# A change to a kernel

A Trainium2 kernel in raw Bass. Each change is traced through the code before it is run; then its result is given, and at the end why.

## The inputs

From the reference program:

~~~python
kernel_name = 'mk_vit_tower_postln_d1_tok_img512_r4_b3beee'
~~~

The reference program's inputs, by name, type and shape:

~~~text
x: float32 [128, 64, 64, 3]
L0_tok_conv_w: float32 [16, 16, 15, 128]
L0_tok_conv_b: float32 [128]
L0_tok_gamma: float32 [128]
L0_tok_beta: float32 [128]
L0_tok_dense_w: float32 [128, 128]
L0_tok_dense_b: float32 [128]
L0_attn_w_qkv: float32 [384, 128]
L0_attn_w_o: float32 [128, 128]
L0_ffn_Wr: float32 [128, 4]
L0_ffn_br: float32 [4]
L0_ffn_Wgate: float32 [4, 128, 4]
L0_ffn_bgate: float32 [4, 4]
L0_ffn_W1: float32 [16, 128, 512]
L0_ffn_W3: float32 [16, 128, 512]
L0_ffn_W2: float32 [16, 512, 128]
~~~

## The kernel

This version passes the check below. Parts that the changes do not touch are left out, as marked.

~~~python
from contextlib import ExitStack
import concourse.bass as bass
from concourse import mybir
ALU = mybir.AluOpType
# ... lines 5 to 10 stand in the diff
QT = 512
NQ = TOKENS // QT
TPQ = QT // P
IMG = 16
IPQ = QT // IMG
HEADS = 8
DK = D // HEADS
SCALE = DK ** -0.5
G = 4
EPG = 4
E = G * EPG
GR = G + 1
HID = 512
HC = HID // P
# ... lines 25 to 38 stand in the diff
        CONV, TOKM, NORM, H0T, QB, KB, VB, ST = bank
        VT = [NORM, H0T]
# ... lines 41 to 47 stand in the diff
        bet = sb("bet", [P, 1])
        dw = sb("dw", [P, D])
        dbcol = sb("dbcol", [P, 1])
        dbrow = sb("dbrow", [P, D])
        wqkv = sb("wqkv", [P, 3 * D])
        wo = sb("wo", [P, D])
        wr = sb("wr", [P, GR * 4])
# ... lines 55 to 61 stand in the diff
        rstd = sb("rstd", [P, TPQ])
        st6b = sb("st6b", [P, TPQ, 6])
        mvb = sb("mvb", [P, TPQ, 2])
        rstdb = sb("rstdb", [P, TPQ])
        veps = sb("veps", [P, TPQ])
        vepsb = sb("vepsb", [P, TPQ])
        yn = sb("yn", [P, TPQ, D])
        yT = sb("yT", [P, QT])
        h0 = sb("h0", [P, TPQ, D])
        h0T = sb("h0T", [P, QT])
        qT = sb("qT", [P, QT])
        kT = sb("kT", [P, QT])
        vT = sb("vT", [P, QT])
        kblk = sb("kblk", [P, HEADS, QT])
        vblkT = sb("vblkT", [P, HEADS, QT])
# ... lines 77 to 92 stand in the diff
        lsh = sb("lsh", [P, R, 4])
        lex = sb("lex", [P, R, 4])
        lsum = sb("lsum", [P, R])
        lrec = sb("lrec", [P, R])
# ... lines 97 to 104 stand in the diff
        psec = sb("psec", [P, R, 4])
        p1 = sb("p1", [P, R])
        p2 = sb("p2", [P, R])
        cum = sb("cum", [P, R])
        keep2 = sb("keep2", [P, R])
        kept = sb("kept", [P, R, 4])
        mask = sb("mask", [P, R, 4])
        mp = sb("mp", [P, R, 4])
# ... lines 113 to 126 stand in the diff
        zeros = sem("zeros")
        ident_ok = sem("ident_ok")
        pool_c = sem("pool_c")
        wconv_ok = sem("wconv_ok")
        conv_ok = sem("conv_ok")
# ... lines 132 to 157 left out
        exp_ok = sem("exp_ok")
        pn_ok = sem("pn_ok")
        pt_ps = sem("pt_ps")
# ... lines 161 to 166 left out
        x1t_ok = sem("x1t_ok")
        lg_ps = sem("lg_ps")
        lsh_ok = sem("lsh_ok")
# ... lines 170 to 187 stand in the diff
            sp.dma_start(tapsum[:, :, :, :], taps).then_inc(dma_w, 16)
            sp.dma_start(wconv[0:RIM, 6:8, :], wrim).then_inc(dma_w, 16)
            def load_x(q, slot):
                sp.dma_start(xcol[:, slot, 0:6, :], xmain[q]).then_inc(x_in[slot], 16)
                sp.dma_start(xcol[0:RIM, slot, 6:8, :], xrim[q]).then_inc(x_in[slot], 16)
            load_x(0, 0)
            load_x(1, 1)
            def blocks(q):
                sp.wait_ge(zeros, 2)
                sp.wait_ge(k_ok, q + 1)
                sp.wait_ge(st_ps, q)
                for h in range(HEADS):
                    sp.dma_start(kblk[DK * h:DK * (h + 1), h, :],
                                 kT[DK * h:DK * (h + 1), :]).then_inc(kblk_in, 16)
                sp.wait_ge(v_ok, q + 1)
                sp.wait_ge(vt_ps, 8 * q)
                for h in range(HEADS):
                    sp.dma_start(vblkT[DK * h:DK * (h + 1), h, :],
                                 vT[DK * h:DK * (h + 1), :]).then_inc(vblk_in, 16)
            for q in range(NQ):
                if q + 2 < NQ:
# ... lines 209 to 223 stand in the diff
            pool.memset(ident[:, :], 0.0).then_inc(pool_c, 1)
# ... lines 225 to 235 stand in the diff
            def rsqrt(dst, tmp, var, eps):
                pool.tensor_scalar(tmp, var, eps, None, ALU.add).then_inc(pool_s, 1)
                steps[0] += 1
                pool.wait_ge(pool_s, steps[0])
                pool.tensor_tensor(dst, tmp, mhalf[:, :], ALU.pow).then_inc(rstd_ok, 1)
            for q in range(NQ):
                pool.wait_ge(var_ok, 2 * q + 1)
# ... lines 243 to 248 stand in the diff
        @block.scalar
        def _(ac):
            for dst, src in ((convb[:, :], conv_b), (gam[:, :], gamma), (bet[:, :], beta),
                             (dbcol[:, :], dense_b)):
                ac.dma_start(dst, src.rearrange("(p a) -> p a", a=1)).then_inc(dma_c, 16)
            for dst, src in ((dw, dense_w), (wqkv, wqkv_t), (wo, wo_t), (wr, wroute)):
# ... lines 255 to 260 stand in the diff
                if q:
                    ac.wait_ge(ytok_ok, q)
                ac.activation(ycT[:, :], CONV[:, :], ACT.Identity, bias=convb[:, 0:1]).then_inc(yct_ok, 1)
            conv_out(0)
            for q in range(NQ):
# ... lines 266 to 271 left out
                ac.activation(qT[:, :], QB[:, :], ACT.Copy, scale=SCALE).then_inc(q_ok, 1)
# ... lines 273 to 275 left out
                ac.activation(kT[:, :], KB[:, :], ACT.Copy).then_inc(k_ok, 1)
# ... lines 277 to 279 left out
                ac.activation(vT[:, :], VB[:, :], ACT.Copy).then_inc(v_ok, 1)
                if q + 1 < NQ:
                    conv_out(q + 1)
                ac.wait_ge(st_ps, q + 1)
                ac.activation(sT[:, :], ST[:, :], ACT.Copy).then_inc(st_ok, 1)
                for j in range(4):
                    ac.wait_ge(vt_ps, 8 * q + 2 * j + 1)
                    if q and j == 0:
                        ac.wait_ge(ctx_ps, q)
                    ac.activation(vblk[:, 8 * j:8 * j + 4, :], VT[0][:, :].rearrange("p (i d) -> p i d", d=D),
# ... lines 290 to 303 stand in the diff
                ac.wait_ge(up_ps, n + 1)
                ac.activation(act[:, s, :], bank[2 * s][:, :], ACT.Silu).then_inc(act_ok, 1)
            def gut_of(n, s):
# ... lines 307 to 316 stand in the diff
            c = [0]
            def step(inst):
                inst.then_inc(dve_s, 1)
                c[0] += 1
            def settled():
                dve.wait_ge(dve_s, c[0])
            dve.wait_ge(dma_w, 32)
            tp = [tapsum[:, i, :, :] for i in range(5)]
            step(nc.vector.tensor_tensor(wconv[:, 0:6, :], tp[0], tp[1], ALU.add))
            step(nc.vector.tensor_tensor(tp[2], tp[2], tp[3], ALU.add))
            settled()
            step(nc.vector.tensor_tensor(wconv[:, 0:6, :], wconv[:, 0:6, :], tp[4], ALU.add))
# ... lines 329 to 335 stand in the diff
                settled()
                for t in range(TPQ):
                    last = nc.vector.bn_aggr(m[:, t, :], st[:, t, :])
                    if t < TPQ - 1:
                        step(last)
                last.then_inc(var_ok, 1)
            for q in range(NQ):
                dve.wait_ge(ytok_ok, q + 1)
                stats(lambda t: TOKM[:, t * P:(t + 1) * P], st6, mv)
                dve.wait_ge(rstd_ok, 2 * q + 1)
                for t in range(TPQ):
                    last = nc.vector.tensor_scalar(yn[:, t, :], TOKM[:, t * P:(t + 1) * P], mv[:, t, 0:1],
                                                   rstd[:, t:t + 1], ALU.subtract, ALU.mult)
                last.then_inc(yn_ok, 1)
                dve.wait_ge(h0_ps, q + 1)
                nc.vector.tensor_tensor(h0[:, :, :], TOKM[:, :].rearrange("p (t d) -> p t d", d=D),
                                        dbrow[:, :].unsqueeze(1).to_broadcast([P, TPQ, D]),
                                        ALU.add).then_inc(h0_ok, 1)
                dve.wait_ge(sc_ps, q + 1)
                s3 = SC[:, :].rearrange("p (a m) -> p a m", m=IMG)
                step(nc.vector.tensor_reduce(smax[:, :], s3, AX.X, ALU.max))
                settled()
                nc.vector.tensor_tensor(sc[:, :, :], s3,
                                        smax[:, :].unsqueeze(2).to_broadcast([P, TPQ * HEADS, IMG]),
                                        ALU.subtract).then_inc(sh_ok, 1)
                for j in range(4):
                    dve.wait_ge(vt_ps, 8 * q + 2 * j + 2)
                    if q and j == 0:
                        dve.wait_ge(ctx_ps, q)
                    nc.vector.tensor_copy(vblk[:, 8 * j + 4:8 * j + 8, :],
# ... lines 366 to 376 stand in the diff
                step(nc.vector.tensor_tensor(res[:, :, :], ATT[:, :].rearrange("p (t d) -> p t d", d=D),
                                             h0[:, :, :], ALU.add))
                settled()
                stats(lambda t: res[:, t, :], st6b, mvb)
                dve.wait_ge(rstd_ok, 2 * q + 2)
                for t in range(TPQ):
                    last = nc.vector.tensor_scalar(x1[:, q * TPQ + t, :], res[:, t, :], mvb[:, t, 0:1],
                                                   rstdb[:, t:t + 1], ALU.subtract, ALU.mult)
                last.then_inc(x1_ok, 1)
                dve.wait_ge(lg_ps, q + 1)
                lv = LG[:, 0:TPQ * GR * 4].rearrange("p (t c) -> p t c", c=GR * 4)
                step(nc.vector.tensor_tensor(lg[:, :, :].rearrange("p (t g) e -> p t (g e)", g=GR), lv,
# ... lines 389 to 393 left out
                nc.vector.tensor_tensor(lsh[:, :, :], lg[:, :, :], b4(lmax), ALU.subtract).then_inc(lsh_ok, 1)
                dve.wait_ge(lex_ok, q + 1)
                step(nc.vector.tensor_reduce(lsum[:, :], lex[:, :, :], AX.X, ALU.add))
                settled()
                step(nc.vector.reciprocal(lrec[:, :], lsum[:, :]))
                settled()
                step(nc.vector.tensor_tensor(gp[:, :, :], lex[:, :, :], b4(lrec), ALU.mult))
                settled()
                other = gp[:, :, :].unsqueeze(2).to_broadcast([P, R, 4, 4])
                own = gp[:, :, :].unsqueeze(3).to_broadcast([P, R, 4, 4])
                trilb = tril[:, :, :].rearrange("p i j -> p (i j)").unsqueeze(1).to_broadcast([P, R, 16])
                f2 = lambda a: a[:, :, :, :].rearrange("p r i j -> p r (i j)")
                step(nc.vector.tensor_tensor(gt[:, :, :, :], other, own, ALU.is_gt))
# ... lines 407 to 417 stand in the diff
                settled()
                step(nc.vector.tensor_tensor(psec[:, :, :], gp[:, :, :], second[:, :, :], ALU.mult))
                settled()
                step(nc.vector.tensor_reduce(p2[:, :], psec[:, :, :], AX.X, ALU.add))
                settled()
                step(nc.vector.tensor_tensor(cum[:, :], p1[:, :], p2[:, :], ALU.add))
                settled()
                step(nc.vector.tensor_scalar(keep2[:, :], cum[:, :], 0.9, None, ALU.is_le))
                settled()
                step(nc.vector.tensor_tensor(kept[:, :, :], second[:, :, :], b4(keep2), ALU.mult))
                settled()
                step(nc.vector.tensor_tensor(mask[:, :, :], first[:, :, :], kept[:, :, :], ALU.add))
                settled()
                step(nc.vector.tensor_tensor(mp[:, :, :], gp[:, :, :], mask[:, :, :], ALU.mult))
                settled()
                step(nc.vector.tensor_reduce(msum[:, :], mp[:, :, :], AX.X, ALU.add))
                settled()
                step(nc.vector.tensor_scalar(msum[:, :], msum[:, :], 1e-9, None, ALU.add))
                settled()
                step(nc.vector.reciprocal(mrec[:, :], msum[:, :]))
                settled()
                step(nc.vector.tensor_tensor(wn[:, :, :], mp[:, :, :], b4(mrec), ALU.mult))
                settled()
# ... lines 441 to 471 stand in the diff
        def _(pe):
            T = nc.tensor
            pe.wait_ge(wconv_ok, 1)
            pe.wait_ge(ident_ok, 1)
            pe.wait_ge(dma_c, 160)
            def conv(q):
# ... lines 478 to 481 left out
                for ch in range(CH):
                    k = P if ch < 6 else RIM
                    last = T.matmul(CONV[:, :], wconv[0:k, ch, :], xcol[0:k, s, ch, :],
                                    start=(ch == 0), stop=(ch == CH - 1))
                last.then_inc(conv_ok, 1)
            def transposes(dst, src):
                for t in range(TPQ):
                    last = T.transpose(dst[:, t * P:(t + 1) * P], src(t), ident[:, :])
                return last
            tile = lambda a: (lambda t: a[:, t * P:(t + 1) * P])
            heads3 = lambda a: (lambda t: a[:, t * HEADS:(t + 1) * HEADS, :].rearrange("p h m -> p (h m)"))
            of_image = lambda a, i: a[:, :, :].rearrange("p h t -> p (h t)")[:, i:HEADS * QT:IPQ]
            conv(0)
            for q in range(NQ):
# ... lines 496 to 505 left out
                T.matmul(H0T[:, :], dw[:, :], yT[:, :], start=True, stop=True).then_inc(h0t_ps, 1)
                for t in range(TPQ):
                    last = T.matmul(TOKM[:, t * P:(t + 1) * P], yT[:, t * P:(t + 1) * P], dw[:, :],
                                    start=True, stop=True)
                last.then_inc(h0_ps, 1)
# ... lines 511 to 517 stand in the diff
                             stop=True).then_inc(done, 1)
                if q + 1 < NQ:
                    conv(q + 1)
# ... lines 521 to 524 left out
                for i in range(IPQ):
                    last = T.matmul(ST[:, i * IMG:(i + 1) * IMG], of_image(kblk, i),
                                    qT[:, i:QT:IPQ], start=True, stop=True)
                last.then_inc(st_ps, 1)
                def value_fill(f):
                    if f >= 2:
                        pe.wait_ge((vt_act, vt_dve)[f % 2], 4 * q + f // 2)
                    for i in range(4 * f, 4 * f + 4):
                        last = T.transpose(VT[f % 2][:, (i % 4) * D:(i % 4 + 1) * D],
                                           of_image(vblkT, i), ident[:, :])
                    last.then_inc(vt_ps, 1)
# ... lines 536 to 538 left out
                pe.wait_ge(st_ok, q + 1)
                transposes(SC, tile(sT)).then_inc(sc_ps, 1)
                for f in range(2, 8):
# ... lines 542 to 548 stand in the diff
                pe.wait_ge(vt_dve, 4 * q + 4)
                for i in range(IPQ):
                    last = T.matmul(CTX[:, i * IMG:(i + 1) * IMG], vblk[:, i, :],
                                    pT[:, i * IMG:(i + 1) * IMG], start=True, stop=True)
                last.then_inc(ctx_ps, 1)
                pe.wait_ge(ctx_ok, q + 1)
                pe.wait_ge(h0_ok, q + 1)
                for t in range(TPQ):
                    last = T.matmul(ATT[:, t * P:(t + 1) * P], ctxT[:, t * P:(t + 1) * P], wo[:, :],
                                    start=True, stop=True)
                last.then_inc(att_ps, 1)
                pe.wait_ge(x1_ok, q + 1)
# ... lines 561 to 598 stand in the diff
    w = np.asarray(conv_w)
    B = x.shape[0]
    S = 16
    xp = np.zeros((B, 66, 66, 3), x.dtype)
    xp[:, 1:65, 1:65] = x
    main = x.reshape(NQ, IPQ, 4, S, 4, S, 3).transpose(3, 5, 6, 0, 2, 4, 1).reshape(6, P, NQ, QT)
    main = np.ascontiguousarray(main.transpose(2, 1, 0, 3))
    cols = np.stack([xp[:, 1:65, 0:64:S], xp[:, 1:65, 17:66:S]])
    cols = cols.reshape(2, NQ, IPQ, 4, S, 4, 3).transpose(0, 4, 6, 1, 3, 5, 2).reshape(RIM, NQ, QT)
    rows = np.stack([xp[:, 0:64:S, 1:65], xp[:, 17:66:S, 1:65]])
    rows = rows.reshape(2, NQ, IPQ, 4, 4, S, 3).transpose(0, 5, 6, 1, 3, 4, 2).reshape(RIM, NQ, QT)
# ... lines 610 to 621 left out
def kernel(**inputs):
    import numpy as np
    import concourse.bacc as bacc
    from concourse.bass_utils import run_bass_kernel_spmd
    g = {k: np.asarray(v) for k, v in inputs.items()}
    main, rim, taps, wrim = host_layout(g["x"], g["L0_tok_conv_w"])
    wroute = np.concatenate([g["L0_ffn_Wr"], g["L0_ffn_Wgate"].transpose(1, 0, 2).reshape(D, 16)], axis=1)
    broute = np.concatenate([g["L0_ffn_br"], g["L0_ffn_bgate"].reshape(16)])
    arrays = {
        "xmain": main, "xrim": rim, "taps": taps, "wrim": wrim,
        "conv_b": g["L0_tok_conv_b"], "gamma": g["L0_tok_gamma"], "beta": g["L0_tok_beta"],
# ... lines 633 to 645 stand in the diff
    got = r.results[0]["out"]
    got = got.transpose(1, 0, 2).reshape(NQ, IMG, IPQ, D).transpose(0, 2, 1, 3)
    return np.ascontiguousarray(got).reshape(NQ * IPQ, IMG, D)
~~~

## The check

Each version is built for the chip and then run in the instruction-level simulator with its race detector on. The run must end, and the outputs must be finite and agree with the reference within bounds. A version can fail by a data race, a semaphore race, a deadlock, NaN or inf, wrong values, a read of memory that it has not written, or a refusal by the build. The simulator fills memory that was never written with NaN and refuses most reads of bytes that still belong to an earlier tile.

## Change 1, to the kernel above

~~~diff
--- before.py
+++ after.py
@@ -5,6 +5,8 @@
 ACT = mybir.ActivationFunctionType
 AX = mybir.AxisListType
 F32 = mybir.dt.float32
+I32 = mybir.dt.int32
+U32 = mybir.dt.uint32
 P = 128
 D = 128
 TOKENS = 2048
@@ -25,14 +27,25 @@
 TILES = TOKENS // P
 CH = 8
 RIM = 96
+CAP = TOKENS + P
+DUMMY = E * CAP
+ROWS = DUMMY + 4 * P
+META = E + 1
+ROW = D + META
+WEXP = 2 * HID + HC * D
+MAXT = P
+K = 4
+SKIP = 4 * ROWS
 TOK_EPS = 1e-3
 LN_EPS = 1e-5
 def build_program(nc, xmain, xrim, taps, wrim, conv_b, gamma, beta, dense_w, dense_b, wqkv_t,
-                  wo_t, wroute, broute, w1, w3, w2, out):
+                  wo_t, wroute, broute, wexp,
+                  lists, sums_even, sums_odd, out):
+    sums = [sums_even, sums_odd]
     ctx = ExitStack()
     with ctx:
-        def sb(name, shape):
-            return ctx.enter_context(nc.sbuf_tensor(name, shape, F32))
+        def sb(name, shape, dt=F32):
+            return ctx.enter_context(nc.sbuf_tensor(name, shape, dt))
         def sem(name):
             return ctx.enter_context(nc.semaphore(name))
         bank = [ctx.enter_context(nc.psum_tensor(f"bank{i}", [P, 512], F32)) for i in range(8)]
@@ -41,7 +54,11 @@
         SC, PT, CTX, ATT = QB, KB, VB, TOKM
         X1T, LG = QB, KB
         ident = sb("ident", [P, P])
-        tapsum = sb("tapsum", [P, 5, 6, D])
+        wall = sb("wall", [P, E * WEXP])
+        half = E // 2 * WEXP
+        xcol = wall[:, half:half + 2 * CH * QT].rearrange("p (s c t) -> p s c t", s=2, c=CH)
+        tapsum = wall[:, half + 2 * CH * QT:half + 2 * CH * QT + 30 * D].rearrange(
+            "p (a c d) -> p a c d", a=5, c=6)
         wconv = sb("wconv", [P, CH, D])
         convb = sb("convb", [P, 1])
         gam = sb("gam", [P, 1])
@@ -55,7 +72,6 @@
         br = sb("br", [P, GR * 4])
         mhalf = sb("mhalf", [P, TPQ])
         tril = sb("tril", [P, 4, 4])
-        xcol = sb("xcol", [P, 2, CH, QT])
         ycT = sb("ycT", [P, QT])
         st6 = sb("st6", [P, TPQ, 6])
         mv = sb("mv", [P, TPQ, 2])
@@ -77,16 +93,15 @@
         vblk = sb("vblk", [P, IPQ, D])
         sT = sb("sT", [P, QT])
         sc = sb("sc", [P, TPQ * HEADS, IMG])
-        pe_ = sb("probs", [P, TPQ * HEADS, IMG])
-        pn = sb("pn", [P, TPQ * HEADS, IMG])
         smax = sb("smax", [P, TPQ * HEADS])
         ssum = sb("ssum", [P, TPQ * HEADS])
         srec = sb("srec", [P, TPQ * HEADS])
         pT = sb("pT", [P, QT])
         ctxT = sb("ctxT", [P, QT])
         res = sb("res", [P, TPQ, D])
-        x1 = sb("x1", [P, TILES, D])
-        x1T = sb("x1T", [P, TILES * P])
+        rows = sb("rows", [P, TILES, ROW])
+        x1 = rows[:, :, 0:D]
+        x1T = sb("x1T", [P, QT])
         R = TPQ * GR
         lg = sb("lg", [P, R, 4])
         lmax = sb("lmax", [P, R])
@@ -97,8 +112,6 @@
         gp = sb("gp", [P, R, 4])
         gt = sb("gt", [P, R, 4, 4])
         eq = sb("eq", [P, R, 4, 4])
-        eqt = sb("eqt", [P, R, 4, 4])
-        gte = sb("gte", [P, R, 4, 4])
         rank = sb("rank", [P, R, 4])
         first = sb("first", [P, R, 4])
         second = sb("second", [P, R, 4])
@@ -113,14 +126,42 @@
         msum = sb("msum", [P, R])
         mrec = sb("mrec", [P, R])
         wn = sb("wn", [P, R, 4])
-        tw = sb("tw", [P, TILES, G, EPG])
-        w1s = sb("w1s", [P, 2, HID])
-        w3s = sb("w3s", [P, 2, HID])
-        w2s = sb("w2s", [P, 2, HC, D])
-        act = sb("act_", [P, 2, HID])
-        gu = sb("gu", [P, 2, HC, P])
-        guT = sb("guT", [P, 2, HC, P])
-        acc = sb("acc", [P, TILES, D])
+        sel = sb("sel", [P, TPQ, E])
+        before = sb("before", [P, P])
+        ones = sb("ones", [P, P])
+        base = sb("base", [P, TPQ + 1, E])
+        pos = sb("pos", [P, TPQ, E])
+        pick = sb("pick", [P, K, TPQ, E])
+        picked = sb("picked", [P, K, TPQ, E])
+        taken = sb("taken", [P, K, TPQ])
+        place = sb("place", [P, K, TPQ])
+        idx = sb("idx", [P, NQ, K * TPQ], I32)
+        tile_no = sb("tile_no", [P, 1])
+        firsts = sb("firsts", [P, E])
+        steps16 = sb("steps16", [P, TILES + 1])
+        ntl = sb("ntl", [P, E])
+        ngt = sb("ngt", [P, E, TILES + 1])
+        ends = sb("ends", [P, E])
+        past = sb("past", [P, E])
+        pastn = sb("pastn", [P, E])
+        tcol = sb("tcol", [P, 4])
+        tmp4 = sb("tmp4", [P, 4])
+        mark = sb("mark", [1, 1])
+        expert_row = sb("expert_row", [1, MAXT], I32)
+        place_row = sb("place_row", [1, MAXT], I32)
+        tail_row = sb("tail_row", [1, E], I32)
+        pairs = sb("pairs", [1, 1], I32)
+        pairf = sb("pairf", [1, 2])
+        xin = kblk[:, 0, 0:2 * P].rearrange("p (s d) -> p s d", s=2)
+        xT = kblk[:, 1, 0:2 * P].rearrange("p (s d) -> p s d", s=2)
+        yw = kblk[:, 2, 0:2 * D].rearrange("p (s d) -> p s d", s=2)
+        filler = sb("filler", [P, ROW])
+        meta = vblk[:, 0:12, :].rearrange("p a b -> p (a b)")[:, 0:84 * META]
+        act = vblkT[:, 0:2, :]
+        gu = vblkT[:, 2:4, :].rearrange("p s (c t) -> p s c t", t=P)
+        guT = vblkT[:, 4:6, :].rearrange("p s (c t) -> p s c t", t=P)
+        ids = sb("ids", [P, 2], I32)
+        acc = wall[:, 0:2 * TILES * D].rearrange("p (a t d) -> p a t d", a=2, t=TILES)
         dma_w = sem("dma_w")
         dma_c = sem("dma_c")
         x_in = [sem("x_in0"), sem("x_in1")]
@@ -170,18 +211,32 @@
         lex_ok = sem("lex_ok")
         pool_s = sem("pool_s")
         dve_s = sem("dve_s")
-        w_in = [sem("w_in0"), sem("w_in1")]
+        w_in = sem("w_in")
+        init_done = sem("init_done")
+        filler_ok = sem("filler_ok")
+        sel_ok = sem("sel_ok")
+        count_ps = sem("count_ps")
+        idx_ok = sem("idx_ok")
+        scattered = sem("scattered")
+        tcol_ok = sem("tcol_ok")
+        trow_ps = sem("trow_ps")
+        table_ok = sem("table_ok")
+        tails = sem("tails")
+        xtile_in = [sem("xtile_in0"), sem("xtile_in1")]
+        xt_ps = sem("xt_ps")
+        xt_ok = sem("xt_ok")
+        yw_ok = sem("yw_ok")
+        added = [sem("added0"), sem("added1")]
+        sums_in = sem("sums_in")
         up_ps = sem("up_ps")
         act_ok = sem("act_ok")
         gu_ok = sem("gu_ok")
         gut_ps = sem("gut_ps")
         gut_ok = sem("gut_ok")
         y_ps = sem("y_ps")
-        acc_ok = sem("acc_ok")
+        ids_ok = sem("ids_ok")
         fin_ok = sem("fin_ok")
         out_done = sem("out_done")
-        NSTEPS = E * TILES
-        N_CONST = 12
         block = ctx.enter_context(nc.Block())
         @block.sync
         def _(sp):
@@ -209,15 +264,34 @@
                     sp.wait_ge(conv_ok, q + 1)
                     load_x(q + 2, q % 2)
                 blocks(q)
-            for e in range(E):
-                if e >= 2:
-                    sp.wait_ge(y_ps, (e - 1) * TILES)
-                s = e % 2
-                sp.dma_start(w1s[:, s, :], w1[e]).then_inc(w_in[s], 16)
-                sp.dma_start(w3s[:, s, :], w3[e]).then_inc(w_in[s], 16)
-                sp.dma_start(w2s[:, s, :, :], w2[e]).then_inc(w_in[s], 16)
+            sp.wait_ge(conv_ok, NQ)
+            for e in range(E // 2, E):
+                sp.dma_start(wall[:, e * WEXP:(e + 1) * WEXP], wexp[e]).then_inc(w_in, 16)
+            sp.wait_ge(table_ok, 1)
+            with sp.Fori(0, E) as e:
+                at = sp.value_load(tail_row[0:1, bass.ds(e, 1)], min_val=0, max_val=DUMMY - P)
+                sp.dma_start(lists[bass.ds(at, P), :], filler[:, :]).then_inc(tails, 16)
+            sp.wait_ge(tails, 16 * E)
+            sp.wait_ge(scattered, 16 * K * TILES)
+            def load_tile(i, s):
+                at = sp.value_load(place_row[0:1, bass.ds(i, 1)], min_val=0, max_val=ROWS - P)
+                sp.dma_start(xin[:, s, :], lists[bass.ds(at, P), 0:D]).then_inc(xtile_in[s], 16)
+                sp.dma_start(meta[:, bass.ds(i * META, META)], lists[bass.ds(at, P), D:ROW]).then_inc(xtile_in[s], 16)
+            load_tile(0, 0)
+            load_tile(1, 1)
+            npairs = sp.value_load(pairs[0:1, 0:1], min_val=1, max_val=40)
+            with sp.Fori(0, npairs) as j:
+                for s in range(2):
+                    sp.wait_ge(xt_ps, j * 2 + (s + 1))
+                    load_tile(j * 2 + (s + 2), s)
+            sp.wait_ge(xt_ps, npairs * 2 + 1)
+            load_tile(npairs * 2 + 2, 0)
+            for a in range(2):
+                sp.wait_ge(added[a], npairs * 16 + 16)
+                sp.dma_start(acc[:, a, :, :], sums[a][0:TOKENS, :].rearrange("(p t) d -> p t d", t=TILES)
+                             ).then_inc(sums_in, 16)
             sp.wait_ge(fin_ok, TILES)
-            sp.dma_start(out, acc[:, :, :]).then_inc(out_done, 16)
+            sp.dma_start(out, acc[:, 0, :, :]).then_inc(out_done, 16)
             sp.wait_ge(out_done, 16)
         @block.gpsimd
         def _(pool):
@@ -225,11 +299,26 @@
             pool.wait_ge(pool_c, 1)
             pool.affine_select(out=ident[:, :], in_=ident[:, :], compare_op=ALU.not_equal, fill=1.0,
                                base=0, pattern=[[-1, P]], channel_multiplier=1).then_inc(ident_ok, 1)
+            pool.memset(filler[:, :], 0.0).then_inc(filler_ok, 1)
+            pool.wait_ge(filler_ok, 1)
+            pool.iota(filler[:, ROW - 1:ROW].bitcast(I32), pattern=[[0, 1]], base=TOKENS,
+                      channel_multiplier=1).then_inc(filler_ok, 1)
+            pool.iota(rows[:, :, ROW - 1:ROW].bitcast(I32), pattern=[[1, TILES], [0, 1]], base=0,
+                      channel_multiplier=TILES).then_inc(ident_ok, 1)
             pool.memset(mhalf[:, :], -0.5).then_inc(pool_c, 1)
             pool.memset(tril[:, :, :], 1.0).then_inc(pool_c, 1)
             pool.wait_ge(pool_c, 3)
             pool.affine_select(out=tril[:, :, :], in_=tril[:, :, :], compare_op=ALU.is_gt, fill=0.0,
                                base=0, pattern=[[1, 4], [-1, 4]], channel_multiplier=0).then_inc(ident_ok, 1)
+            pool.memset(ones[:, :], 1.0).then_inc(ident_ok, 1)
+            pool.memset(before[:, :], 1.0).then_inc(pool_c, 1)
+            pool.wait_ge(pool_c, 4)
+            pool.affine_select(out=before[:, :], in_=before[:, :], compare_op=ALU.is_gt, fill=0.0,
+                               base=0, pattern=[[1, P]], channel_multiplier=-1).then_inc(ident_ok, 1)
+            for dst, pat, mul in ((tile_no[:, :], [[0, 1]], 1), (firsts[:, :], [[CAP, E]], 0),
+                                  (steps16[:, :], [[P, TILES + 1]], 0)):
+                pool.iota(dst, pattern=pat, base=0, channel_multiplier=mul,
+                          allow_small_or_imprecise_dtypes=True).then_inc(ident_ok, 1)
             pool.memset(kblk[:, :, :], 0.0).then_inc(zeros, 1)
             pool.memset(vblkT[:, :, :], 0.0).then_inc(zeros, 1)
             steps = [0]
@@ -243,6 +332,34 @@
                 rsqrt(rstd[:, :], veps[:, :], mv[:, :, 1], TOK_EPS)
                 pool.wait_ge(var_ok, 2 * q + 2)
                 rsqrt(rstdb[:, :], vepsb[:, :], mvb[:, :, 1], LN_EPS)
+                pool.wait_ge(idx_ok, q + 1)
+                for k in range(K):
+                    for t in range(TPQ):
+                        pool.indirect_dma_start(
+                            out=lists, out_offset=bass.IndirectOffsetOnAxis(
+                                ap=idx[:, q, k * TPQ + t:k * TPQ + t + 1].bitcast(U32), axis=0),
+                            in_=rows[:, q * TPQ + t, :], in_offset=None,
+                            bounds_check=ROWS - 1, oob_is_err=False).then_inc(scattered, 16)
+            pool.memset(mark[:, :], 0.0).then_inc(pool_c, 1)
+            pool.wait_ge(pool_c, 5)
+            pool.wait_ge(init_done, 48)
+            for s in range(2):
+                pool.indirect_dma_start(
+                    out=sums[s], out_offset=bass.IndirectOffsetOnAxis(
+                        ap=filler[:, ROW - 1:ROW].bitcast(U32), axis=0),
+                    in_=filler[:, 0:D], in_offset=None, bounds_check=TOKENS + P - 1,
+                    compute_op=ALU.add).then_inc(added[s], 16)
+            pool.wait_ge(table_ok, 1)
+            npairs = pool.value_load(pairs[0:1, 0:1], min_val=1, max_val=40)
+            with pool.Fori(0, npairs) as j:
+                for s in range(2):
+                    pool.wait_ge(yw_ok, j * 2 + (s + 2))
+                    pool.wait_ge(added[s], j * 16 + 16)
+                    pool.tensor_tensor(mark[:, :], mark[:, :], mark[:, :], ALU.add)
+                    pool.indirect_dma_start(
+                        out=sums[s], out_offset=bass.IndirectOffsetOnAxis(ap=ids[:, s:s + 1].bitcast(U32), axis=0),
+                        in_=yw[:, s, :], in_offset=None, bounds_check=TOKENS + P - 1,
+                        compute_op=ALU.add).then_inc(added[s], 16)
             for t in range(NQ):
                 pool.wait_ge(var_ok, 2 * NQ + t + 1)
                 rsqrt(rstdb[:, :], vepsb[:, :], mvb[:, :, 1], LN_EPS)
@@ -255,6 +372,14 @@
                 ac.dma_start(dst[:, :], src).then_inc(dma_c, 16)
             ac.dma_start(dbrow[:, :], dense_b.partition_broadcast(P)).then_inc(dma_c, 16)
             ac.dma_start(br[:, :], broute.partition_broadcast(P)).then_inc(dma_c, 16)
+            for e in range(E // 2):
+                ac.dma_start(wall[:, e * WEXP:(e + 1) * WEXP], wexp[e]).then_inc(w_in, 16)
+            ac.wait_ge(filler_ok, 2)
+            for a in range(2):
+                ac.dma_start(sums[a].rearrange("(n p) d -> p n d", p=P),
+                             filler[:, 0:D].unsqueeze(1).to_broadcast([P, TILES + 1, D])).then_inc(init_done, 16)
+            ac.dma_start(lists[DUMMY:ROWS, :].rearrange("(n p) d -> p n d", p=P),
+                         filler[:, :].unsqueeze(1).to_broadcast([P, 4, ROW])).then_inc(init_done, 16)
             ac.wait_ge(dma_c, 160)
             def conv_out(q):
                 ac.wait_ge(conv_ok, q + 1)
@@ -290,14 +415,14 @@
                                   ACT.Copy).then_inc(vt_act, 1)
                     if j == 1:
                         ac.wait_ge(sh_ok, q + 1)
-                        ac.activation(pe_[:, :, :], sc[:, :, :], ACT.Exp).then_inc(exp_ok, 1)
+                        ac.activation(sc[:, :, :], sc[:, :, :], ACT.Exp).then_inc(exp_ok, 1)
                 ac.wait_ge(pt_ps, q + 1)
                 ac.activation(pT[:, :], PT[:, :], ACT.Copy).then_inc(pt_ok, 1)
                 ac.wait_ge(ctx_ps, q + 1)
                 ac.activation(ctxT[:, :].rearrange("p (m i) -> p m i", i=IPQ),
                               CTX[:, :].rearrange("p (i m) -> p m i", i=IPQ), ACT.Copy).then_inc(ctx_ok, 1)
                 ac.wait_ge(x1t_ps, q + 1)
-                ac.activation(x1T[:, q * QT:(q + 1) * QT], X1T[:, :], ACT.Copy).then_inc(x1t_ok, 1)
+                ac.activation(x1T[:, :], X1T[:, :], ACT.Copy).then_inc(x1t_ok, 1)
                 ac.wait_ge(lsh_ok, q + 1)
                 ac.activation(lex[:, :, :], lsh[:, :, :], ACT.Exp).then_inc(lex_ok, 1)
             def silu_of(n, s):
@@ -307,10 +432,15 @@
                 ac.wait_ge(gut_ps, n + 1)
                 ac.activation(guT[:, s, :, :], bank[4 + s][:, :].rearrange("p (c t) -> p c t", t=P),
                               ACT.Copy).then_inc(gut_ok, 1)
-            with ac.Fori(0, NSTEPS // 2) as k:
+            ac.wait_ge(table_ok, 1)
+            npairs = ac.value_load(pairs[0:1, 0:1], min_val=1, max_val=40)
+            silu_of(0, 0)
+            silu_of(1, 1)
+            gut_of(0, 0)
+            with ac.Fori(0, npairs) as j:
                 for s in range(2):
-                    silu_of(k * 2 + s, s)
-                    gut_of(k * 2 + s, s)
+                    silu_of(j * 2 + (s + 2), s)
+                    gut_of(j * 2 + (s + 1), 1 - s)
         @block.vector
         def _(dve):
             N_Q = 0
@@ -329,7 +459,9 @@
             settled()
             nc.vector.tensor_tensor(wconv[:, 0:6, :], wconv[:, 0:6, :], tp[2], ALU.add).then_inc(wconv_ok, 1)
             dve.wait_ge(dma_c, 160)
-            dve.wait_ge(ident_ok, 2)
+            dve.wait_ge(ident_ok, 8)
+            step(nc.vector.tensor_copy(base[:, 0, :], firsts[:, :]))
+            settled()
             def stats(src, st, m):
                 for t in range(TPQ):
                     step(nc.vector.bn_stats(st[:, t, :], src(t)))
@@ -366,11 +498,11 @@
                                           VT[1][:, :].rearrange("p (i d) -> p i d", d=D)).then_inc(vt_dve, 1)
                     if j == 1:
                         dve.wait_ge(exp_ok, q + 1)
-                        step(nc.vector.tensor_reduce(ssum[:, :], pe_[:, :, :], AX.X, ALU.add))
+                        step(nc.vector.tensor_reduce(ssum[:, :], sc[:, :, :], AX.X, ALU.add))
                         settled()
                         step(nc.vector.reciprocal(srec[:, :], ssum[:, :]))
                         settled()
-                        nc.vector.tensor_tensor(pn[:, :, :], pe_[:, :, :],
+                        nc.vector.tensor_tensor(sc[:, :, :], sc[:, :, :],
                                                 srec[:, :].unsqueeze(2).to_broadcast([P, TPQ * HEADS, IMG]),
                                                 ALU.mult).then_inc(pn_ok, 1)
                 dve.wait_ge(att_ps, q + 1)
@@ -407,11 +539,11 @@
                 step(nc.vector.tensor_tensor(eq[:, :, :, :], other, own, ALU.is_equal))
                 step(nc.vector.tensor_reduce(p1[:, :], gp[:, :, :], AX.X, ALU.max))
                 settled()
-                step(nc.vector.tensor_tensor(f2(eqt), f2(eq), trilb, ALU.mult))
-                settled()
-                step(nc.vector.tensor_tensor(f2(gte), f2(gt), f2(eqt), ALU.add))
-                settled()
-                step(nc.vector.tensor_reduce(rank[:, :, :], gte[:, :, :, :], AX.X, ALU.add))
+                step(nc.vector.tensor_tensor(f2(eq), f2(eq), trilb, ALU.mult))
+                settled()
+                step(nc.vector.tensor_tensor(f2(gt), f2(gt), f2(eq), ALU.add))
+                settled()
+                step(nc.vector.tensor_reduce(rank[:, :, :], gt[:, :, :, :], AX.X, ALU.add))
                 settled()
                 step(nc.vector.tensor_scalar(first[:, :, :], rank[:, :, :], 0.0, None, ALU.is_equal))
                 step(nc.vector.tensor_scalar(second[:, :, :], rank[:, :, :], 1.0, None, ALU.is_equal))
@@ -441,31 +573,115 @@
                 wv = wn[:, :, :].rearrange("p (t g) e -> p t g e", g=GR)
                 for t in range(TPQ):
                     step(nc.vector.scalar_tensor_tensor(
-                        out=tw[:, q * TPQ + t, :, :], in0=wv[:, t, 0, :].unsqueeze(2).to_broadcast([P, G, EPG]),
+                        out=rows[:, q * TPQ + t, D:D + E].rearrange("p (g e) -> p g e", g=G),
+                        in0=wv[:, t, 0, :].unsqueeze(2).to_broadcast([P, G, EPG]),
                         scalar=float(G ** -0.5), in1=wv[:, t, 1:GR, :], op0=ALU.mult, op1=ALU.mult))
-            step(nc.vector.tensor_copy(acc[:, :, :], x1[:, :, :]))
-            settled()
-            def gated(n, s):
-                dve.wait_ge(act_ok, n + 1)
+                mk = mask[:, :, :].rearrange("p (t g) e -> p t g e", g=GR)
+                fi = first[:, :, :].rearrange("p (t g) e -> p t g e", g=GR)
+                ke = kept[:, :, :].rearrange("p (t g) e -> p t g e", g=GR)
+                s4 = lambda a: a[:, :, :].rearrange("p t (g e) -> p t g e", g=G)
+                over_e = lambda a: a[:, :, 0, :].unsqueeze(3).to_broadcast([P, TPQ, G, EPG])
+                nc.vector.tensor_tensor(s4(sel), over_e(mk), mk[:, :, 1:GR, :], ALU.mult).then_inc(sel_ok, 1)
+                for k, (a, b) in enumerate(((fi, fi), (fi, ke), (ke, fi), (ke, ke))):
+                    step(nc.vector.tensor_tensor(s4(pick[:, k]), over_e(a), b[:, :, 1:GR, :], ALU.mult))
+                settled()
+                step(nc.vector.tensor_reduce(taken[:, :, :], pick[:, :, :, :], AX.X, ALU.add))
+                dve.wait_ge(count_ps, q + 1)
+                if q:
+                    step(nc.vector.tensor_copy(base[:, 0, :], base[:, TPQ, :]))
+                    settled()
+                for t in range(TPQ):
+                    step(nc.vector.tensor_tensor(base[:, t + 1, :], base[:, t, :],
+                                                 LG[:, 192 + t * E:192 + (t + 1) * E], ALU.add))
+                    settled()
+                step(nc.vector.tensor_tensor(pos[:, :, :], LG[:, 128:192].rearrange("p (t e) -> p t e", e=E),
+                                             base[:, 0:TPQ, :], ALU.add))
+                settled()
+                te = lambda a: a[:, :, :, :].rearrange("p k t e -> p k (t e)")
+                step(nc.vector.tensor_tensor(
+                    te(picked), te(pick),
+                    pos[:, :, :].rearrange("p t e -> p (t e)").unsqueeze(1).to_broadcast([P, K, TPQ * E]), ALU.mult))
+                step(nc.vector.tensor_scalar(taken[:, :, :], taken[:, :, :], -float(SKIP), float(SKIP),
+                                             ALU.mult, ALU.add))
+                settled()
+                step(nc.vector.tensor_reduce(place[:, :, :], picked[:, :, :, :], AX.X, ALU.add))
+                settled()
+                nc.vector.tensor_tensor(idx[:, q, :].rearrange("p (k t) -> p k t", k=K), place[:, :, :],
+                                        taken[:, :, :], ALU.add).then_inc(idx_ok, 1)
+            rowsn = base[:, TPQ, :]
+            step(nc.vector.tensor_tensor(ntl[:, :], rowsn, firsts[:, :], ALU.subtract))
+            settled()
+            step(nc.vector.tensor_tensor(ngt[:, :, :], ntl[:, :].unsqueeze(2).to_broadcast([P, E, TILES + 1]),
+                                         steps16[:, :].unsqueeze(1).to_broadcast([P, E, TILES + 1]), ALU.is_gt))
+            settled()
+            step(nc.vector.tensor_reduce(ntl[:, :], ngt[:, :, :], AX.X, ALU.add))
+            settled()
+            step(nc.vector.tensor_tensor_scan(ends[:, :], ones[:, 0:E], ntl[:, :], 0.0, ALU.mult, ALU.add))
+            settled()
+            step(nc.vector.tensor_scalar(past[:, :], ends[:, :], tile_no[:, 0:1], None, ALU.is_le))
+            step(nc.vector.tensor_scalar(pairf[0:1, 0:1], ends[0:1, E - 1:E], 0.5, 0.25, ALU.mult, ALU.add))
+            settled()
+            step(nc.vector.tensor_tensor(pastn[:, :], past[:, :], ntl[:, :], ALU.mult))
+            step(nc.vector.tensor_reduce(tcol[:, 0:1], past[:, :], AX.X, ALU.add))
+            settled()
+            step(nc.vector.tensor_reduce(tcol[:, 1:2], pastn[:, :], AX.X, ALU.add))
+            step(nc.vector.tensor_scalar(tcol[:, 2:3], tcol[:, 0:1], float(E - 1), None, ALU.min))
+            step(nc.vector.tensor_scalar(tmp4[:, 0:1], tcol[:, 0:1], float(CAP), None, ALU.mult))
+            settled()
+            step(nc.vector.tensor_tensor(tmp4[:, 1:2], tile_no[:, :], tcol[:, 1:2], ALU.subtract))
+            settled()
+            nc.vector.scalar_tensor_tensor(out=tcol[:, 3:4], in0=tmp4[:, 1:2], scalar=float(P), in1=tmp4[:, 0:1],
+                                           op0=ALU.mult, op1=ALU.add).then_inc(tcol_ok, 1)
+            dve.wait_ge(trow_ps, 1)
+            step(nc.vector.tensor_copy(expert_row[:, :], LG[0:1, 0:P]))
+            step(nc.vector.tensor_scalar(place_row[:, :], LG[0:1, P:2 * P], float(ROWS - P), None, ALU.min))
+            step(nc.vector.tensor_copy(tail_row[:, :], base[0:1, TPQ, :]))
+            step(nc.vector.tensor_copy(pairs[:, :], pairf[0:1, 0:1]))
+            dve.wait_ge(dve_s, c[0])
+            nc.vector.tensor_copy(tmp4[:, 2:3], tile_no[:, :]).then_inc(table_ok, 1)
+            npairs = dve.value_load(pairs[0:1, 0:1], min_val=1, max_val=40)
+            def put_xt(i, s):
+                dve.wait_ge(xt_ps, i + 1)
+                nc.vector.tensor_copy(xT[:, s, :], bank[7][:, 0:P]).then_inc(xt_ok, 1)
+            def gated(i, s):
+                dve.wait_ge(act_ok, i + 1)
                 nc.vector.tensor_tensor(gu[:, s, :, :].rearrange("p c t -> p (c t)"), act[:, s, :],
                                         bank[2 * s + 1][:, :], ALU.mult).then_inc(gu_ok, 1)
-            with dve.Fori(0, E) as e:
-                for t in range(TILES):
-                    n = e * TILES + t
-                    gated(n, t % 2)
-                    dve.wait_ge(y_ps, n + 1)
-                    dve.wait_ge(acc_ok, n)
-                    nc.vector.scalar_tensor_tensor(
-                        out=acc[:, t, :], in0=bank[6 + t % 2][:, 0:D],
-                        scalar=tw[:, t, :, :].rearrange("p g e -> p (g e)")[:, bass.ds(e, 1)],
-                        in1=acc[:, t, :], op0=ALU.mult, op1=ALU.add).then_inc(acc_ok, 1)
-            dve.wait_ge(acc_ok, NSTEPS)
+            put_xt(0, 0)
+            put_xt(1, 1)
+            gated(0, 0)
+            dve.wait_ge(up_ps, 1)
+            put_xt(2, 0)
+            gated(1, 1)
+            nc.vector.memset(tmp4[:, 3:4], 0.0).then_inc(yw_ok, 1)
+            with dve.Fori(0, npairs) as j:
+                for s in range(2):
+                    i = j * 2 + (s + 1)
+                    p_ = 1 - s
+                    dve.wait_ge(up_ps, i + 1)
+                    put_xt(i + 2, p_)
+                    dve.wait_ge(gut_ps, i)
+                    gated(i + 1, s)
+                    e = dve.value_load(expert_row[0:1, bass.ds(j * 2 + s, 1)], min_val=0, max_val=E - 1)
+                    dve.wait_ge(y_ps, i)
+                    dve.wait_ge(added[s], j * 16 + 16)
+                    nc.vector.tensor_copy(ids[:, s:s + 1], meta[:, bass.ds((j * 2 + s) * META + E, 1)].bitcast(I32)
+                                          ).then_inc(ids_ok, 1)
+                    dve.wait_ge(ids_ok, i)
+                    nc.vector.tensor_scalar(yw[:, s, :], bank[6][:, 0:D],
+                                            meta[:, bass.ds((j * 2 + s) * META + e, 1)], None,
+                                            ALU.mult).then_inc(yw_ok, 1)
+            dve.wait_ge(sums_in, 32)
+            step(nc.vector.tensor_tensor(acc[:, 0, :, :], acc[:, 0, :, :], acc[:, 1, :, :], ALU.add))
+            settled()
+            step(nc.vector.tensor_tensor(acc[:, 0, :, :], acc[:, 0, :, :], x1, ALU.add))
+            settled()
             for qq in range(NQ):
-                stats(lambda t: acc[:, qq * TPQ + t, :], st6b, mvb)
+                stats(lambda t: acc[:, 0, qq * TPQ + t, :], st6b, mvb)
                 dve.wait_ge(rstd_ok, 2 * NQ + qq + 1)
                 for t in range(TPQ):
                     i = qq * TPQ + t
-                    nc.vector.tensor_scalar(acc[:, i, :], acc[:, i, :], mvb[:, t, 0:1],
+                    nc.vector.tensor_scalar(acc[:, 0, i, :], acc[:, 0, i, :], mvb[:, t, 0:1],
                                             rstdb[:, t:t + 1], ALU.subtract, ALU.mult).then_inc(fin_ok, 1)
                 dve.wait_ge(fin_ok, (qq + 1) * TPQ)
         @block.tensor
@@ -511,7 +727,7 @@
                 pe.wait_ge(h0t_ok, q + 1)
                 if q:
                     pe.wait_ge(x1t_ok, q)
-                    pe.wait_ge(lsh_ok, q)
+                    pe.wait_ge(idx_ok, q)
                 for i, (dst, done) in enumerate(((KB, k_ps), (VB, v_ps), (QB, q_ps))):
                     j = (1, 2, 0)[i]
                     T.matmul(dst[:, :], wqkv[:, j * D:(j + 1) * D], h0T[:, :], start=True,
@@ -542,7 +758,7 @@
                     value_fill(f)
                 pe.wait_ge(pn_ok, q + 1)
                 pe.wait_ge(k_ok, q + 1)
-                transposes(PT, heads3(pn)).then_inc(pt_ps, 1)
+                transposes(PT, heads3(sc)).then_inc(pt_ps, 1)
                 pe.wait_ge(pt_ok, q + 1)
                 pe.wait_ge(v_ok, q + 1)
                 pe.wait_ge(vt_act, 4 * q + 4)
@@ -561,38 +777,60 @@
                 transposes(X1T, lambda t: x1[:, q * TPQ + t, :]).then_inc(x1t_ps, 1)
                 pe.wait_ge(x1t_ok, q + 1)
                 for t in range(TPQ):
-                    i = q * TPQ + t
-                    last = T.matmul(LG[:, t * GR * 4:(t + 1) * GR * 4], x1T[:, i * P:(i + 1) * P], wr[:, :],
+                    last = T.matmul(LG[:, t * GR * 4:(t + 1) * GR * 4], x1T[:, t * P:(t + 1) * P], wr[:, :],
                                     start=True, stop=True)
                 last.then_inc(lg_ps, 1)
-            pe.wait_ge(lsh_ok, NQ)
-            with pe.Fori(0, E // 2) as e2:
-                for half in range(2):
-                    pe.wait_ge(w_in[half], e2 * 48 + 48)
-                    for t in range(TILES):
-                        n = e2 * (2 * TILES) + half * TILES + t
-                        s = t % 2
-                        up, gate = bank[2 * s], bank[2 * s + 1]
-                        lhs = x1T[:, t * P:(t + 1) * P]
-                        if not (half == 0 and t < 2):
-                            pe.wait_ge(gu_ok, n - 1)
-                        else:
-                            pe.wait_ge(gu_ok, e2 * (2 * TILES) if t == 0 else e2 * (2 * TILES))
-                        T.matmul(up[:, :], lhs, w1s[:, half, :], start=True, stop=True)
-                        T.matmul(gate[:, :], lhs, w3s[:, half, :], start=True, stop=True).then_inc(up_ps, 1)
-                        pe.wait_ge(gu_ok, n + 1)
-                        for c4 in range(HC):
-                            last = T.transpose(bank[4 + s][:, c4 * P:(c4 + 1) * P], gu[:, s, c4, :], ident[:, :])
-                        last.then_inc(gut_ps, 1)
-                        pe.wait_ge(gut_ok, n + 1)
-                        if half or t >= 2:
-                            pe.wait_ge(acc_ok, n - 1)
-                        else:
-                            pe.wait_ge(acc_ok, e2 * (2 * TILES))
-                        for c4 in range(HC):
-                            last = T.matmul(bank[6 + s][:, 0:D], guT[:, s, c4, :], w2s[:, half, c4, :],
-                                            start=(c4 == 0), stop=(c4 == HC - 1))
-                        last.then_inc(y_ps, 1)
+                pe.wait_ge(sel_ok, q + 1)
+                pe.wait_ge(ident_ok, 8)
+                selv = sel[:, :, :].rearrange("p t e -> p (t e)")
+                T.matmul(LG[:, 128:192], before[:, :], selv, start=True, stop=True)
+                T.matmul(LG[:, 192:256], ones[:, :], selv, start=True, stop=True).then_inc(count_ps, 1)
+            pe.wait_ge(tcol_ok, 1)
+            T.matmul(LG[0:1, 0:P], tcol[:, 2:3], ident[:, :], start=True, stop=True)
+            T.matmul(LG[0:1, P:2 * P], tcol[:, 3:4], ident[:, :], start=True, stop=True).then_inc(trow_ps, 1)
+            pe.wait_ge(table_ok, 1)
+            pe.wait_ge(w_in, 16 * E)
+            npairs = pe.value_load(pairs[0:1, 0:1], min_val=1, max_val=40)
+            def x_transpose(i, s, loads):
+                pe.wait_ge(xtile_in[s], loads)
+                T.transpose(bank[7][:, 0:P], xin[:, s, :], ident[:, :]).then_inc(xt_ps, 1)
+            def up(i, s):
+                e = pe.value_load(expert_row[0:1, bass.ds(i, 1)], min_val=0, max_val=E - 1)
+                pe.wait_ge(xt_ok, i + 1)
+                T.matmul(bank[2 * s][:, :], xT[:, s, :], wall[:, bass.ds(e * WEXP, HID)], start=True, stop=True)
+                T.matmul(bank[2 * s + 1][:, :], xT[:, s, :], wall[:, bass.ds(e * WEXP + HID, HID)],
+                         start=True, stop=True).then_inc(up_ps, 1)
+            def hidden_transpose(i, s):
+                pe.wait_ge(gu_ok, i + 1)
+                for c4 in range(HC):
+                    last = T.transpose(bank[4 + s][:, c4 * P:(c4 + 1) * P], gu[:, s, c4, :], ident[:, :])
+                last.then_inc(gut_ps, 1)
+            def down(i, s):
+                e = pe.value_load(expert_row[0:1, bass.ds(i, 1)], min_val=0, max_val=E - 1)
+                pe.wait_ge(gut_ok, i + 1)
+                for c4 in range(HC):
+                    last = T.matmul(bank[6][:, 0:D], guT[:, s, c4, :],
+                                    wall[:, bass.ds(e * WEXP + 2 * HID + c4 * D, D)],
+                                    start=(c4 == 0), stop=(c4 == HC - 1))
+                last.then_inc(y_ps, 1)
+            x_transpose(0, 0, 32)
+            pe.wait_ge(xt_ok, 1)
+            x_transpose(1, 1, 32)
+            up(0, 0)
+            up(1, 1)
+            pe.wait_ge(xt_ok, 2)
+            x_transpose(2, 0, 64)
+            hidden_transpose(0, 0)
+            with pe.Fori(0, npairs) as j:
+                for s in range(2):
+                    i = j * 2 + (s + 1)
+                    pe.wait_ge(gu_ok, i)
+                    up(i + 1, s)
+                    pe.wait_ge(xt_ok, i + 2)
+                    x_transpose(i + 2, 1 - s, j * 32 + 64 + 32 * s)
+                    hidden_transpose(i, 1 - s)
+                    pe.wait_ge(yw_ok, i)
+                    down(i - 1, s)
 def host_layout(x, conv_w):
     import numpy as np
     x = np.asarray(x)
@@ -633,13 +871,17 @@
         "dense_w": g["L0_tok_dense_w"], "dense_b": g["L0_tok_dense_b"],
         "wqkv_t": g["L0_attn_w_qkv"].T, "wo_t": g["L0_attn_w_o"].T,
         "wroute": wroute, "broute": broute,
-        "w1": g["L0_ffn_W1"], "w3": g["L0_ffn_W3"],
-        "w2": g["L0_ffn_W2"].reshape(E, HC, P, D).transpose(0, 2, 1, 3),
+        "wexp": np.concatenate([g["L0_ffn_W1"], g["L0_ffn_W3"],
+                                g["L0_ffn_W2"].reshape(E, HC, P, D).transpose(0, 2, 1, 3).reshape(E, P, HC * D)],
+                               axis=2),
     }
     arrays = {k: np.ascontiguousarray(v) for k, v in arrays.items()}
     nc = bacc.Bacc("TRN2", target_bir_lowering=False, num_devices=1)
     args = [nc.dram_tensor(f"in_{k}", v.shape, mybir.dt.from_np(v.dtype), kind="ExternalInput").ap()
             for k, v in arrays.items()]
+    args.append(nc.dram_tensor("lists", (ROWS, ROW), F32, kind="Internal").ap())
+    for name in ("sums_even", "sums_odd"):
+        args.append(nc.dram_tensor(name, (TOKENS + P, D), F32, kind="Internal").ap())
     out = nc.dram_tensor("out", (P, TILES, D), F32, kind="ExternalOutput").ap()
     build_program(nc, *args, out)
     r = run_bass_kernel_spmd(nc, [{f"in_{k}": v for k, v in arrays.items()}], core_ids=[0])
~~~

### Trace

1. Diff in order.
   - Constants: CAP=2048+128=2176, DUMMY=34816, ROWS=35328, META=17, ROW=145, WEXP=1536, SKIP=141312.
   - Buffers: `wall` holds all expert weights, with `xcol`, `tapsum` and `acc` as views. `xin`, `xT` and `yw` lie in kblk, `meta` in vblk, and `act`, `gu` and `guT` in vblkT. `rows` contains x1, and `x1T` shrinks to QT.
   - Semaphores: `w_in` becomes single, and routing, tile and `added` semaphores are new.
   - SP: weight loads, tail fill, tile loads and sums loads.
   - Pool: iotas, scatters and the accumulate loop.
   - ACT: first-half weights, DRAM init, in-place exp and a pipelined silu.
   - DVE: in-place softmax and ranking, counts, tile table and a pipelined loop.
   - PE: counts in LG 128:256 and a pipelined expert loop.
   - Host: `wexp` and three DRAM scratch tensors.

2. Does SBUF fit? `wall` is 24576 floats. kblk and vblkT are 8192, vblk 4096, rows 2320, and the rest about 13000. The total is near 52165 floats, or 208660 bytes, against about 212800 usable. The margin is at most about 4 KiB. View bounds: 12288+8192+3840=24320 ≤ 24576, and meta needs 84*17=1428 ≤ 1536.

3. `wall` overlays. ACT loads experts 0..7 below column 12288, where neither xcol nor tapsum lies. SP loads experts 8..15 only after `sp.wait_ge(conv_ok, NQ)`; conv also follows `wconv_ok`, so tapsum has been consumed. PE waits `w_in` for 16*16, the full total from both queues.

4. Pool constants. `ident_ok` gets ident, rows iota, tril, ones, before, tile_no, firsts and steps16, which is 8. DVE waits 8, and PE waits 8 before the count matmul. `before` keeps 1 where m-p>0, so its product as lhsT counts earlier partitions. `filler` is memset, waited on, then given its iota; ACT waits `filler_ok` 2.

5. In-place edits. Exp over `sc` follows `sh_ok`. The reduce and reciprocal are settled before the multiply into `sc`, and PE reads after `pn_ok`. DVE rewrites `sc` in the next q only after `att_ps`, hence after the PT transposes. `eq` and `gt` are overwritten elementwise, each after `settled()`. x1T for q+1 is written after `x1t_ps`, which PE raises after its LG matmuls of q.

6. Counts. PE writes LG 128:256 after `sel_ok`; DVE read the logits long before and touches LG again only after `count_ps`. The next KB write waits `idx_ok` q, which follows the read for `pos`. Each group has one matmul, so a second `start=True` in the bank clears bits but not data, as the Trainium skill's PSUM page says.

7. Indices. Each pick k has at most one expert. A taken pick gets 0 plus the position; an untaken one gets 141312, above `ROWS - 1`, and is skipped with `oob_is_err=False`. All integers are below 2^24. The scattered rows have x1, weights and the iota column complete before `idx_ok`, since settled() covers the weight writes.

8. Table. `ntl` counts 128j < count over 17 steps, which is ceil(count/128). The scan gives inclusive ends, and `past` sums to the expert of each tile. Beyond the last tile, place is DUMMY+128k, clamped to 35200=ROWS-P. `pairf` is total/2+0.25; nearest rounding gives ceil(total/2). The worst total is 64+16=80, hence 40 pairs, within the bound. The Trainium skill does not state the rounding of this cast.

9. Does a tile load read unwritten list rows? The tail fill writes 128 rows at each list's end; the highest start is 15*2176+2048=34688=DUMMY-P. SP waits `tails` 256 and `scattered` 1024. There are 4*4*4=64 scatters, so 1024 is reached. Tail and scatter regions are disjoint. DUMMY rows come from the ACT init. Late loads follow `added`≥16 through DVE and PE, and Pool starts that chain after `init_done` 48.

10. Tile semaphores. Each tile adds 32. The PE prologue uses 32, 32 and 64. In the loop at j=0, s=0, tile 3 in slot 1 waits 64; at s=1, tile 4 in slot 0 waits 96. SP reloads slot s after `xt_ps` 2j+s+1. For n pairs SP loads tiles 0..2n+1 and then 2n+2; PE's last transpose is i+2=2n+2. The counts match.

11. First trip, i=1. PE has `gu_ok`≥1, then runs up(2,0) into banks 0 and 1, whose tile 0 was read by ACT and DVE. It needs `xt_ok` 3, supplied by the prologue's `put_xt(2,0)`. It transposes tile 3 to bank 7, waits `gu_ok` 2 and transposes hidden tile 1 into bank 5. It then waits `yw_ok` 1, given by the memset, and runs down(0). DVE waits `up_ps` 2, copies tile 3 to xT[1], waits `gut_ps` 1 and `act_ok` 3, then gates tile 2. With `y_ps` 1 and `added[0]` 16 it writes ids and yw, giving `yw_ok` 2. Pool waits exactly 2. No cycle appears.

12. A middle trip, j=5, s=1: i=12. up(13,1) waits `gu_ok` 12, which covers tile 11. The hidden transpose of tile 12 uses bank 4, whose tile 10 was evacuated before down(10) through `gut_ok` 11. Bank 6 is free at `yw_ok` 12. ACT's rewrite of guT[0] follows `gut_ps` 13, after down(10); matmuls complete in program order.

13. Last trip. DVE gates 2n+1 and copies 2n+2, ACT makes silu 2n+1 and gut 2n, and PE goes down to 2n-1. Table indices stay ≤82. SP waits each `added` for 16n+16. acc covers wall columns 0:4096, while late dummy ups use expert 15 at 23040. Final sums, x1 addition and norm are ordered by `sums_in` 32 and settled().

14. Accumulates. The next one into the same `sums[s]` waits `added[s]`, and the two parities use separate DRAM tensors. Tokens are unique in a tile, and filler ids are 2048+p, also unique. The bound 2175 matches 17*128 rows. Id p*16+t matches the `(p t)` read-back.

15. Does `pool.tensor_tensor(mark[:, :], mark[:, :], mark[:, :], ALU.add)` race with its predecessor? It rereads its own output, and nothing waits on a mark operation. At j=0, s=1 the waits `yw_ok` 3 and `added[1]` 16 do not include the earlier one. The cell is one partition, served by one Q7 core. The Trainium skill's GPSIMD page says a core starts instruction N+1 after finishing its share of N, and places the stale read between different cores. That orders the pair on the chip. Whether the detector credits it is open, and this is the main doubt.

16. The fault candidates left are the unguarded mark chain and the half-pair rounding; neither leads to a certain failure. The riskiest new access is the scatter-add from `yw` with `ids`, closed by `pool.wait_ge(yw_ok, j * 2 + (s + 2))` and by DVE's wait on `added[s]` before it reuses the slot. The forecast is a pass, with a data race on `mark` as the alternative.

Verdict before the run: it passes the check (chance of passing: 69 in 100).

### Result

The version failed with a data race.

~~~text
RaceCondition: Single-core race (core 0)
READ(mark) without proper synchronization with prior op WRITE(mark) which is Pool instruction #105, but this READ is only synchronized with Pool instructions through #102.
Prior Instruction I-640 :  PL TensorTensor wait:S[added0]>=R[Pool_tmp_637] out=[dt.float32@mark_set:[[1, 1], [1, 1]]] in=[dt.float32@mark_set:[[1, 1], [1, 1]], dt.float32@mark_set:[[1, 1], [1, 1]]] op=AluOpType.add 
Current Instruction I-648 :  PL TensorTensor wait:S[added1]>=R[Pool_tmp_637] out=[dt.float32@mark_set:[[1, 1], [1, 1]]] in=[dt.float32@mark_set:[[1, 1], [1, 1]], dt.float32@mark_set:[[1, 1], [1, 1]]] op=AluOpType.add 
~~~

## Trying a fix

Step 15 found this: I-640 is the mark add of s=0, I-648 that of s=1. The read is synchronized only through Pool #102, while the write is #105. The repair here supplies a completion count. Since `rsqrt` counts `pool_s` statically, a separate semaphore serves this loop.

~~~diff
--- before.py
+++ after.py
@@ -236,4 +236,5 @@
         y_ps = sem("y_ps")
         ids_ok = sem("ids_ok")
+        mark_ok = sem("mark_ok")
         fin_ok = sem("fin_ok")
         out_done = sem("out_done")
@@ -354,7 +355,8 @@
             with pool.Fori(0, npairs) as j:
                 for s in range(2):
+                    pool.wait_ge(mark_ok, j * 2 + s)
                     pool.wait_ge(yw_ok, j * 2 + (s + 2))
                     pool.wait_ge(added[s], j * 16 + 16)
-                    pool.tensor_tensor(mark[:, :], mark[:, :], mark[:, :], ALU.add)
+                    pool.tensor_tensor(mark[:, :], mark[:, :], mark[:, :], ALU.add).then_inc(mark_ok, 1)
                     pool.indirect_dma_start(
                         out=sums[s], out_offset=bass.IndirectOffsetOnAxis(ap=ids[:, s:s + 1].bitcast(U32), axis=0),
~~~

Before add number 2j+s, exactly 2j+s adds have raised `mark_ok`, so the wait covers the preceding write, also across the back edge; at j=0, s=0 it asks for 0. The next increment follows the wait, so it adds no semaphore race and no cycle. One semaphore and no SBUF are added. The run stopped in the first trip, so a later fault in the expert loop or the final norm may still be hidden. Chance of passing: 76 in 100.

The patched version passed the check.

The run confirms that the added wait removes the reported race and that nothing later fails this check; it was not run on a chip. The patch cures the reported race: `mark_ok` is raised by each addition's completion and awaited before the next addition reads. On a chip the wait should change no output, because the cell is a dummy that always holds 0. Each addition now waits for the one before it, and no printed overlap between the two `sums` tensors is given up. The wait could equally stand directly before the addition, after the wait on `added[s]`.

## Why change 1 failed

The rule that decides the case comes from the message: Pool program order alone does not count as synchronization. `yw_ok` is raised by DVE and `added[s]` by a DMA, and neither follows the preceding addition. Before the change there was no `mark`, and `rsqrt` waited on `pool_s` between its dependent Pool operations.

A chip would not get wrong data from this pair (not run). `mark` is 0.0 after a memset guarded by `pool_c` 5, every sum is 0+0, and no data path uses the result. Both operands also start at the same partition, so one core serves both, and the GPSIMD page says that a core finishes its share before starting the next instruction. Here the page is laxer than the checker.

The trace in hindsight. Step 15 had the pair and left open only whether "the detector credits" same-core order; step 16 then forecast a pass. Chip order was allowed to weigh on a question about the checker. The printed code already showed how the kernel treats Pool dependences: `rsqrt` waits between its own two Pool operations, and the memset of `mark` is followed by `pool.wait_ge(pool_c, 5)`. The addition alone lacked an increment of its own that a wait could count. Step 15's words that nothing waits on a mark operation hold for the additions only, since the wait for `pool_c` 5 covers the memset of `mark`.

Step 16 also named half-pair rounding as a candidate. The patched version has the same `pairf` lines, so it is no fault under this check. Step 8's worst total of 80 tiles is one too many: 8192 rows over 16 lists need at most 79, since (8192 + 16*127)/128 is below 80. Its bound of 40 pairs still holds. The other counts recomputed here hold: 256 for `w_in`, 1024 for `scattered` and 34688 for the highest tail.

To carry over. When a Pool compute instruction reads what an earlier Pool instruction wrote, in a loop or not, require before the read an explicit drain or a wait that covers the completion of that write, directly or through a chain of other waits. Same-core order on the chip does not satisfy this race detector, even for a dummy cell.
